# A change to a kernel

A Trainium2 kernel in raw Bass. Each change is traced through the code before it is run; then its result is given, and at the end why.

## The inputs

The reference program's inputs, by name, type and shape:

~~~text
x: float32 [4, 1024, 512]
cond_1024: float32 [4, 512]
L0_cond_ln_g: float32 [512]
L0_cond_ln_b: float32 [512]
L0_cond_Wg: float32 [512, 512]
L0_cond_bg: float32 [512]
L0_cond_Wb: float32 [512, 512]
L0_cond_bb: float32 [512]
L0_cond_Wqkv: float32 [1536, 512]
L0_cond_bqkv: float32 [1536]
L0_cond_Wp: float32 [512, 512]
L0_cond_bp: float32 [512]
L0_cond_W1: float32 [2048, 512]
L0_cond_b1: float32 [2048]
L0_cond_W2: float32 [512, 2048]
L0_cond_b2: float32 [512]
~~~

## The kernel

This version passes the check below. Parts that the changes do not touch are left out, as marked.

~~~python
from contextlib import ExitStack
import concourse.bass as bass
from concourse import mybir
ALU = mybir.AluOpType
ACT = mybir.ActivationFunctionType
AX = mybir.AxisListType
F32 = mybir.dt.float32
FR = mybir.dt.float32r
F16 = mybir.dt.float16
BF16 = mybir.dt.bfloat16
EPS = 1e-05
SPLIT = [(0, 0), (0, 1), (1, 0)]
# ... lines 13 to 62 left out
def conditioned_attention(nc, x, cond, ln_g, ln_b, Wg, bg, Wb, bb, Wqkv, bqkv, Wp, bp, out):
    B, N, D = x.shape
    HD = 32
    H = D // HD
    DC = D // 128
    NV = B * H
    NT = B * N // 128
    ITERS = NV // 4
    PAIRS = NT // 2
    LEAD = N // 256 + 1
    QW = N // 4
# ... lines 74 to 85 left out
    gb_d = nc.dram_tensor("gain_bias_scratch", [PAIRS, 2, D], F32, kind="Internal").ap()
# ... lines 87 to 93 left out
    with ExitStack() as ctx:
        def sb(name, shape, dt=F32):
            return ctx.enter_context(nc.sbuf_tensor(name, shape, dt))
        def sem(name):
            return ctx.enter_context(nc.semaphore(name))
        ps_st = ctx.enter_context(nc.psum_tensor("ps_st", [128, 3, 512], F32))
        ps_a = ctx.enter_context(nc.psum_tensor("ps_a", [128, 2, 512], F32))
        ps_o = ctx.enter_context(nc.psum_tensor("ps_o", [128, 512], F32))
        ps_s = ctx.enter_context(nc.psum_tensor("ps_s", [128, 512], F32))
        ps_w = ctx.enter_context(nc.psum_tensor("ps_w", [128, 512], F32))
# ... lines 104 to 108 left out
        bqk_s = sb("bqk_s", [128, DC, 3])
        bv_s = sb("bv_s", [128, D])
        bp_s = sb("bp_s", [128, D])
        gq_s = sb("gq_s", [128, 2, D])
# ... lines 113 to 121 left out
        o_stage = sb("o_stage", [128, 2, 512])
        sum_t = sb("sum_t", [128, 4, N // 128])
        rcp_t = sb("rcp_t", [128, 4, N // 128])
        x_tile = sb("x_tile", [128, 2, D])
        h_tile = sb("h_tile", [128, 2, D])
        bn_t = sb("bn_t", [128, 2, 6])
        mv_t = sb("mv_t", [128, 2, 2])
        std_t = sb("std_t", [128, 2, 2])
# ... lines 130 to 132 left out
        att_t = sb("att_t", [128, 2, DC, 128])
        scale_t = sb("scale_t", [128, 2, DC, 128])
        res_t = sb("res_t", [128, 2, D])
        oT_s = sb("oT_s", [128, 2, 2, DC, 128], FR)
        h1_t = sb("h1_t", [128, 2, D])
        y_t = sb("y_t", [128, 2, D])
        obn_t = sb("obn_t", [128, 2, 6])
        omv_t = sb("omv_t", [128, 2, 2])
        ostd_t = sb("ostd_t", [128, 2, 2])
# ... lines 142 to 147 stand in the diff
        q_rows = qkT_s[:].rearrange("p a b n -> p (a b) n").bitcast(F32)
        acc = [x_tile[:, 0, :], x_tile[:, 1, :], h_tile[:, 0, :], h_tile[:, 1, :]] + [q_rows[:, t, :] for t in range(4)]
# ... lines 150 to 156 left out
        fin_nb = p32[:, 2, 192:200]
        id_ready = sem("id_ready")
# ... lines 159 to 164 stand in the diff
        w_turned = sem("w_turned")
        w_high = sem("w_high")
# ... lines 167 to 172 stand in the diff
        qk_in = [sem(f"qk_in{s}") for s in range(4)]
        v_in = [sem(f"v_in{s}") for s in range(4)]
# ... lines 175 to 190 left out
        gq_in = sem("gq_in")
        ln_stat = sem("ln_stat")
        ln_pool = sem("ln_pool")
# ... lines 194 to 257 left out
        def need(eng, semaphore, value):
            if not isinstance(value, int) or value > 0:
                eng.wait_ge(semaphore, value)
        wqkv_rows = Wqkv.rearrange("(j c) d -> c j d", c=3)
        chunks = [("g", 0, c, Wg[c * 128:(c + 1) * 128, :]) for c in range(DC)]
        chunks += [("g", 1, c, Wb[c * 128:(c + 1) * 128, :]) for c in range(DC)]
# ... lines 264 to 272 stand in the diff
        ST_AFTER[0:3] = [12 - 16, 15 - 16, 14 - 16]
        ST_BANK_WIDE = [0, 1] * 8
        ST_AFTER_WIDE = [r - 2 for r in range(16)]
        A_LEAD = 16 + 8 + 1
# ... lines 277 to 289 left out
        def ring_plan(mode):
            plan, users, order = {}, {}, 0
            for n in range(68):
                s, pos = n // 17, n % 17
                k, ahead, item = RING_PLACE[pos]
                bank = BARE_BANK[n] if mode == "bare" else WIDE_BANK[n] if mode == "tiles" else (A_LEAD + n) % 2
# ... lines 296 to 304 left out
        BARE_BANK = [1, 0] + [2, 1, 0] * 17 + [1, 0] * 4 + [2] + [1, 0] * 3
        WIDE_BANK = [3, 1, 0] * 7 + [1, 0] + [3, 1, 0] * 15
# ... lines 307 to 311 left out
        def ring_uses(i, s, k, mode):
            base = A_LEAD + 68 * i
            return [(i + (s + ahead) // 4, (s + ahead) % 4, item, base + order, bank, base + user + 1,
                     2 * (i - FIRST_OUTS) + (0 if fill < 0 else fill) + ONE if fill else 0)
                    for ahead, item, order, bank, user, fill in RING_PLAN[mode].get((s, k), [])]
        def evacuated(stages, step):
            stage = stages.get(step - 1)
            return stage[0] if stage and (stage[1] == 1 or stage[0] < 2) else None
        TAKEN_AT = {step: fill for fill, step in EVACUATED.items()}
        TAKEN_BARE = {step: fill for fill, step in EVACUATED_BARE.items()}
        SUM_SLOT = [3, 7]
# ... lines 323 to 330 stand in the diff
            return turned[pair % 2] if lead else turned[0]
        def lead_done(pair, fill):
# ... lines 333 to 335 left out
        def bank_of(fill, lead):
            return LEAD_BANK[fill] if lead else ps_w[:]
# ... lines 338 to 341 left out
        FIN_BANK = [ps_st[:, 0, :], ps_st[:, 1, :], ps_st[:, 2, :], ps_a[:, 0, :], ps_a[:, 1, :], ps_w[:], ps_s[:], ps_o[:]]
        RING_ALL = max(use[3] for s in range(4) for k in range(8) for use in ring_uses(LAST, s, k, "last")) + 1
        A_BANK = [ps_a[:, 0, :], ps_a[:, 1, :], ps_w[:], ps_st[:, 2, :]]
        block = ctx.enter_context(nc.Block())
        @block.sync
        def _(sp):
            def load_gain(dst, dst_sem, pair):
# ... lines 349 to 378 stand in the diff
                return part.rearrange("b t p c n -> (b t p) c n")
            def load_x(pair, a):
                sp.dma_start(x_tile[:, a, :], x_rows[bass.ds((2 * pair + a) * 128, 128), :]).then_inc(x_in[a], 16)
            def store_rows(pair, fill, lead=False):
# ... lines 383 to 385 left out
                for part in range(2):
                    dst = qk_pairs[2 * w + part, bass.ds(pair // per, 1), bass.ds(pair % per, 1), :, 2 * half:2 * half + 2, :]
                    sp.dma_start(dst.rearrange("b t p c n -> (b t p) c n"),
# ... lines 389 to 412 left out
            def store_att(v, s):
                slot = s % 2
# ... lines 415 to 418 left out
            def store_sums(v, s):
                slot = s % 2
# ... lines 421 to 445 left out
            def load_acc(t):
                if t == 0:
                    sp.wait_ge(tile_mm, 8 * PAIRS)
                T = 2 * END + t
                sp.dma_start(acc[t], x_rows[T * 128:(T + 1) * 128, :]).then_inc(acc_in[t // 4], 16)
            def load_pre(t):
# ... lines 452 to 459 left out
                sp.dma_start(att_t[:, a, 0:DC - 1], at_tile(att_tiles, 2 * END + t)[:, 0:DC - 1]).then_inc(pre_in[a], 16)
                per = N // 128
                T = 2 * END + t
                part = rcp_tiles[T // per:T // per + 1, T % per:T % per + 1, :, 0:DC - 1]
                for s in range(4):
                    sp.dma_start(scale_t[32 * s:32 * s + 32, a, 0:DC - 1],
                                 part[:, :, s].rearrange("b t c n -> (b t) c n").to_broadcast([32, DC - 1, 128])
                                 ).then_inc(pre_in[a], 16)
            def store_fin(v, s):
                slot = s % 2
                sp.wait_ge(end_normed, s + 1)
# ... lines 471 to 485 stand in the diff
                    store_v(p, a, late=2)
# ... lines 487 to 489 left out
                sp.wait_ge(qk_out[s], 64 * (LEAD - 1) + ONE)
# ... lines 491 to 497 stand in the diff
                store_v(LEAD - 2, a, late=2)
# ... lines 499 to 508 left out
            def iteration(i, tiles, norms, outs, first=False, last=False, gather=False, late=True, keep=False):
                pair = i - FIRST_OUTS
                for s in range(4):
                    u = 4 * i + s
                    for k in range(8):
                        step = 8 * s + k
                        if step == 0:
                            if norms:
                                sp.wait_ge(ln_pool, 8 * (i + LEAD + 1))
# ... lines 518 to 520 left out
                            wait_pairs(i + LEAD if tiles else PAIRS)
# ... lines 522 to 581 left out
            for half in range(2):
                sp.wait_ge(fin_normed, half + 1)
                for e in range(2):
                    sp.dma_start(fin_t[3 * HD:4 * HD, e * QW + half * 128:e * QW + half * 128 + 128],
                                 o_stage[HD * e:HD * e + HD, 1, half * 128:half * 128 + 128]).then_inc(fin_in[half], 16)
# ... lines 587 to 594 left out
        def _(pe):
            f_ident = ident[:]
            def split_product(dst, left, right, count=range(12)):
                for n in count:
# ... lines 599 to 627 stand in the diff
                    if lead:
                        before = LEAD_BEFORE[fill]
                        if before >= 0 or pair > 0:
                            pe.wait_ge(tile_ev, lead_done(pair + before // 8, before % 8) + PAIR_BEFORE)
# ... lines 632 to 638 stand in the diff
                    return
                if fill == 2 and part == 0 and lo == 0:
                    pe.wait_ge(tile_ev, (lead_done(pair, 1) if lead else 8 * pair + 2) + PAIR_BEFORE)
                hT = turned_of(pair, lead)
                if fill < 6:
                    w, chunk = (fill - 2) // 2, 2 * (fill % 2) + part
                    for n in range(2 * lo, 2 * hi):
                        d, (lp, rp) = n // 3, SPLIT[n % 3]
                        mm = pe.matmul(bank[:, part * 256:(part + 1) * 256],
                                       wqkv_s[:, lp, w, d, chunk * 128:(chunk + 1) * 128], hT[:, rp, d, :],
                                       start=(n == 0), stop=(n == 11))
                else:
                    tokens = slice((fill - 6) * 128, (fill - 5) * 128)
                    mm = split_product(bank, hT[:, :, :, tokens], wqkv_s[:, :, 2], range(6 * part + lo, 6 * part + hi))
                if part == 1 and hi == 6:
                    mm.then_inc(tile_mm, 1)
            def out_part(pair, a, part, lo=0, hi=6):
# ... lines 656 to 659 left out
                mm = split_product(ps_w[:], oT_s[:, a], wp_s[:], range(6 * part + lo, 6 * part + hi))
                if part == 1 and hi == 6:
                    mm.then_inc(out_projected, 1)
# ... lines 663 to 685 left out
            def weighted(g, s, k, near=False):
# ... lines 687 to 694 left out
                for e in range(4):
                    mm = pe.matmul(ps_o[HD * e:HD * e + HD, 0:QW], v_head[:, s, k, :], p_of(s, near)[:, k, e * QW:(e + 1) * QW],
# ... lines 697 to 699 left out
            def chain_sum(g, s, h, near=False):
# ... lines 701 to 704 left out
                for n, slab in enumerate(slabs):
# ... lines 706 to 711 left out
                    for e in range(4):
                        mm = pe.matmul(ps_s[HD * e:HD * e + HD, 0:QW], root_s[:], p_of(s, near)[:, slab, e * QW:(e + 1) * QW],
                                       start=(h == 0 and n == 0), stop=(h == 1 and slab == SUM_SLOT[1]))
                mm.then_inc(sum_done, 1)
            def slab_sums(g, s, j):
# ... lines 717 to 719 left out
                for k in (2 * j, 2 * j + 1):
                    for e in range(4):
                        mm = pe.matmul(ps_s[HD * e:HD * e + HD, 0:QW], root_s[:], p_of(s, False)[:, k, e * QW:(e + 1) * QW],
                                       start=(k == 0), stop=(k == 7))
                if j % 2:
                    mm.then_inc(sum_done, 1)
            def fin_part(n):
                t = FIN_ORDER[n]
                pe.wait_ge(fin_lo, t % 2 + 1)
                rows = slice(t * 128, (t + 1) * 128)
                for m, (left, rp) in enumerate(((fin_high, 0), (fin_high, 1), (fin_low, 0))):
                    mm = pe.matmul(FIN_BANK[n], left[:, rows], wp_s[:, rp, DC - 1, :], start=False, stop=(m == 2))
                mm.then_inc(fin_projected, 1)
            def pre_part(t):
# ... lines 734 to 737 left out
                    pe.wait_ge(pre_added, t)
                for n in range(9):
# ... lines 740 to 756 stand in the diff
                    a_item(0, v, item, m, m % 2, m - 1)
                if step in LEAD_STAGE:
# ... lines 759 to 867 left out
            for n, t in enumerate(FIN_ORDER):
# ... lines 869 to 876 left out
                pe.matmul(FIN_BANK[n], f_ident, acc[t], start=True, stop=False)
            for m in range(2, 8):
# ... lines 879 to 898 stand in the diff
                if fill < 2:
                    nc.scalar.activation(turned_of(pair, lead)[:, 0, :, fill * 128:(fill + 1) * 128],
                                         bank.rearrange("p (c n) -> p c n", c=DC), ACT.Copy).then_inc(tile_hi, 1)
                    return
                w, half = (fill - 2) // 2, fill % 2
                act.wait_ge(qk_out[half], 64 * pair + (0 if lead else 32 * w) + ONE)
                for c in range(2):
                    high = nc.scalar.activation(qk_slot(fill, 0, lead)[:, c * 256:(c + 1) * 256], bank[:, c * 256:(c + 1) * 256],
                                                ACT.Identity, bias=bqk_s[:, 2 * half + c, w:w + 1])
                high.then_inc(tile_hi, 1)
            def out_high(pair, a):
                act.wait_ge(out_normed, 2 * pair + a + 1 + OUT_BEFORE)
                act.wait_ge(out_projected, 2 * (pair - 1) + a + 1 + OUT_BEFORE)
                nc.scalar.activation(oT_s[:, a, 0], att_t[:, a], ACT.Copy).then_inc(out_hi, 1)
            def take_out(v, s, end=False):
# ... lines 914 to 916 left out
                nc.scalar.activation(o_stage[:, s % 2, 0:QW], ps_o[:, 0:QW], ACT.Copy).then_inc(o_taken, 1)
            def store_att(v, s):
                act.wait_ge(o_taken, v + 1)
                for e in range(4):
                    nc.scalar.dma_start(att_heads[bass.ds(v, 1), e].rearrange("v d n -> (v d) n"),
                                        o_stage[HD * e:HD * e + HD, s % 2, 0:QW]).then_inc(att_out[s % 2], 16)
            def take_sums(v, s):
                act.wait_ge(sum_done, 2 * v + 2)
                nc.scalar.activation(o_stage[:, s % 2, QW:2 * QW], ps_s[:, 0:QW], ACT.Copy).then_inc(s_taken, 1)
            def pre_split(t):
# ... lines 927 to 931 left out
                nc.scalar.activation(oT_s[:, t % 2, 0, 0:DC - 1], att_t[:, t % 2, 0:DC - 1], ACT.Copy).then_inc(pre_high, 1)
            def exps(i, step, paired, tiles, behind, chained):
# ... lines 934 to 939 left out
                elif paired and not chained and k % 4 == 2:
                    freed, count = pair_added, 2 * v + 2 * FIRST_BARE + half + 1
                for e in range(2):
                    act.wait_ge(st_ready, n + e + 1)
                    if e == 0:
                        need(act, freed, count)
                    nc.scalar.activation(p_of(step // 8, tiles)[:, k, e * 512:(e + 1) * 512], ps_st[:, (ST_BANK_WIDE if tiles else ST_BANK)[2 * k + e], :], ACT.Exp
# ... lines 947 to 957 stand in the diff
                pair = i - FIRST_OUTS
                tiles, last = mode == "tiles", mode == "last"
                for step in range(32):
                    s, k = step // 8, step % 8
                    fill = TAKEN_AT.get(step) if tiles else None
# ... lines 963 to 965 left out
                    if first and step < 2:
                        tile_high(LEAD, step)
                    paired = not last or s < 2
                    if joining and step == 8:
                        act.wait_ge(tile_mm, 8 * PAIRS)
# ... lines 971 to 996 left out
            for half in range(2):
                act.wait_ge(fin_normed, half + 1)
                for e in range(2, 4):
                    nc.scalar.dma_start(fin_t[3 * HD:4 * HD, e * QW + half * 128:e * QW + half * 128 + 128],
                                        o_stage[HD * e:HD * e + HD, 1, half * 128:half * 128 + 128]).then_inc(fin_in[half], 16)
            for half in range(2):
                for slot in range(2):
                    act.wait_ge(att_out[slot], ATT_LAST + 64 * (1 - slot))
                act.wait_ge(fin_in[half], 64)
                parts = [rows.rearrange("p (e h n) -> p e h n", h=2, n=128)[:, :, half] for rows in (fin_high, fin_t)]
                nc.scalar.activation(parts[0], parts[1], ACT.Copy).then_inc(fin_hi, 1)
            for n, t in enumerate(FIN_ORDER):
                if n in ACT_TILES:
                    act.wait_ge(fin_scaled, ACT_TILES.index(n) + 1)
                    nc.scalar.activation(acc[t], FIN_BANK[n], ACT.Identity, scale=fin_std[:, n, 1:2], bias=fin_nb[:, n:n + 1])
                    nc.scalar.activation(fin_copy[ACT_TILES.index(n)], FIN_BANK[n], ACT.Copy).then_inc(fin_act, 1)
        @block.vector
        def _(dve):
# ... lines 1015 to 1052 stand in the diff
                    dve.wait_ge(tile_hi, 6 * pair + fill + 1)
                    high, low = (turned_of(pair, lead)[:, e, :, fill * 128:(fill + 1) * 128] for e in range(2))
                    V.tensor_tensor(low, bank.rearrange("p (c n) -> p c n", c=DC), high.bitcast(F32), ALU.subtract
                                    ).then_inc(tile_ev, 1)
                elif fill < 6:
                    w, half = (fill - 2) // 2, fill % 2
                    dve.wait_ge(tile_hi, 6 * pair + fill + 1)
                    for c in range(2):
                        cols = slice(c * 256, (c + 1) * 256)
                        rest = V.scalar_tensor_tensor(out=qk_slot(fill, 1, lead)[:, cols], in0=bank[:, cols],
# ... lines 1063 to 1066 left out
                else:
# ... lines 1068 to 1070 left out
                    V.tensor_tensor(v_parts[:, a, :, :], bank.rearrange("p (h d) -> p h d", h=H),
                                    bv_s[:].rearrange("p (h d) -> p h d", h=H), ALU.add).then_inc(tile_ev, 1)
# ... lines 1073 to 1094 left out
            def end_norm(v, s):
                dve.wait_ge(o_taken, v + 1)
                dve.wait_ge(s_taken, v + 1)
                rows, sums = o_stage[:, s % 2, 0:QW], o_stage[:, s % 2, QW:2 * QW]
# ... lines 1099 to 1101 left out
            def last_norm():
# ... lines 1103 to 1105 left out
                for half in range(2):
                    cols = slice(half * 128, half * 128 + 128)
                    V.reciprocal(fin_rcp[:, cols], ps_s[:, cols]).then_inc(fin_chain, 1)
                for half in range(2):
                    cols = slice(half * 128, half * 128 + 128)
# ... lines 1111 to 1122 left out
            def fin_rows(n):
                t = FIN_ORDER[n]
                dve.wait_ge(fin_pow, n // 2 + 1)
                if n in ACT_TILES:
                    V.tensor_tensor(fin_nb[:, n:n + 1], fin_std[:, n, 0:1], fin_std[:, n, 1:2], ALU.mult).then_inc(fin_scaled, 1)
                    return
                V.scalar_tensor_tensor(out=acc[t], in0=FIN_BANK[n], scalar=fin_std[:, n, 0:1], in1=gq_s[:, 0, :],
                                       op0=ALU.add, op1=ALU.mult).then_inc(fin_chain, 1)
                done = 6 + n - sum(m < n for m in ACT_TILES)
                dve.wait_ge(fin_chain, done)
                V.scalar_tensor_tensor(out=acc[t], in0=acc[t], scalar=fin_std[:, n, 1:2], in1=FIN_BANK[n],
                                       op0=ALU.mult, op1=ALU.add).then_inc(fin_y, 1)
            def ring_item(s, item, m, bank):
                dve.wait_ge(a_ready, m + 1)
                V.tensor_reduce(half_max[:, s % 2, item:item + 1], A_BANK[bank], AX.X, ALU.max).then_inc(a_used, 1)
            def ring_row(g, s, m, bank):
                dve.wait_ge(a_ready, m + 1)
                need(dve, row_in[s % 2], 64 * g + 32 * (s // 2))
                row = A_BANK[bank][0:8, 0:128]
                V.tensor_copy(max_rows[:, s % 2, 0, :], row).then_inc(max_chain, 1)
                dve.wait_ge(max_chain, 12 * g + 3 * s + 2)
                V.tensor_tensor(max_rows[:, s % 2, 1, :], row, max_rows[:, s % 2, 0, :].bitcast(F32), ALU.subtract
                                ).then_inc(max_chain, 1)
                dve.wait_ge(max_chain, 12 * g + 3 * s + 3)
                dve.sem_inc(a_used, 1)
            def max_negated(g, s, m_last):
                dve.wait_ge(a_used, m_last + 1)
                V.tensor_reduce(neg_max[:, s % 2, :], half_max[:, s % 2, :].rearrange("p (t h) -> p t h", h=2), AX.X, ALU.max,
# ... lines 1151 to 1163 stand in the diff
                    v, item = lead_item(m)
                    if item == 16:
# ... lines 1166 to 1168 left out
                    if (v, item) == (0, 15):
                        max_negated(0, 0, m)
# ... lines 1171 to 1178 stand in the diff
                for s in range(4):
                    for k in range(8):
                        step = 8 * s + k
                        uses = ring_uses(i, s, k, mode)
                        def ring(some):
                            for g, sa, item, m, bank, *_ in some:
                                if item == 16:
                                    ring_row(g, sa, m, bank)
# ... lines 1187 to 1247 left out
        def _(pool):
            G = nc.gpsimd
            for semaphore in start_at_one:
                pool.sem_inc(semaphore, ONE)
# ... lines 1252 to 1257 stand in the diff
            G.memset(ident[:], 0.0).then_inc(id_zero, 1)
            pool.wait_ge(id_zero, 1)
            G.affine_select(out=ident[:], in_=ident[:], compare_op=ALU.not_equal, fill=1.0, base=0,
                            pattern=[[-1, 128]], channel_multiplier=1).then_inc(id_ready, 1)
            pool.wait_ge(id_ready, 1)
            for a in range(2):
                pool.sem_inc(y_out[a], 16)
            def power(mv, std, chain):
                G.tensor_tensor(std[:, 1:2], mv[:, 1:2], eps_s[:, 0:1], ALU.add)
                pool.drain()
                G.tensor_tensor(std[:, 1:2], std[:, 1:2], minus_half[:, 0:1], ALU.pow).then_inc(chain, 1)
                pool.drain()
            def norm_scale(pair, a):
                pool.wait_ge(ln_stat, 2 * pair + a + 1)
                need(pool, tile_mm, 8 * (pair - 1) + a + 1)
                power(mv_t[:, a, :], std_t[:, a, :], ln_pool)
                G.tensor_scalar(h_tile[:, a, :], x_tile[:, a, :], mv_t[:, a, 0:1], std_t[:, a, 1:2], ALU.subtract, ALU.mult
                                ).then_inc(ln_pool, 1)
            def norm_gain(pair, a):
                h = h_tile[:, a, :]
                pool.wait_ge(ln_pool, 8 * pair + 4 * a + 2)
                pool.wait_ge(gq_in, 16 * pair + 16)
                G.tensor_tensor(h, h, gq_s[:, 0, :], ALU.mult).then_inc(ln_pool, 1)
# ... lines 1281 to 1310 left out
            def pre_norm(t):
                pool.wait_ge(pre_in[t % 2], 80 * (t // 2) + 80)
                rows = att_t[:, t % 2, 0:DC - 1]
                G.tensor_tensor(rows, rows, scale_t[:, t % 2, 0:DC - 1], ALU.mult).then_inc(pre_normed, 1)
            def pre_rest(t):
                pool.wait_ge(pre_high, t + 1)
                both = oT_s[:, t % 2, :, 0:DC - 1]
# ... lines 1318 to 1351 left out
            def fin_power(m):
                pool.wait_ge(fin_stat, 2 * m + 2)
                both = slice(2 * m, 2 * m + 2)
# ... lines 1355 to 1357 left out
                G.tensor_tensor(fin_std[:, both, 1], fin_std[:, both, 1], minus_half[:], ALU.pow).then_inc(fin_pow, 1)
            def fin_last(n, taken, count):
                t = FIN_ORDER[n]
                if n in ACT_TILES:
                    pool.wait_ge(fin_act, taken)
                    G.tensor_tensor(acc[t], acc[t], gq_s[:, 0, :], ALU.mult).then_inc(fin_pool, 1)
                    pool.wait_ge(fin_pool, count + 1)
                    G.tensor_tensor(acc[t], acc[t], fin_copy[ACT_TILES.index(n)], ALU.add).then_inc(fin_pool, 1)
# ... lines 1366 to 1368 left out
                G.tensor_tensor(acc[t], acc[t], gq_s[:, 1, :], ALU.add).then_inc(fin_ready, 1)
            def pair_add(g, s, j, near=False):
# ... lines 1371 to 1378 left out
                    pool.wait_ge(pv_done, total + 2 * h + 2)
                G.tensor_tensor(p[:, 4 * h + 3, :], p[:, 4 * h + 2 - j % 2, :], p[:, 4 * h + 3, :], ALU.add).then_inc(pair_added, 1)
# ... lines 1381 to 1394 stand in the diff
                    out_scale(pair, 1, count)
                else:
# ... lines 1397 to 1465 left out
~~~

## The check

Each version is built for the chip and then run in the instruction-level simulator with its race detector on. The run must end, and the outputs must be finite and agree with the reference within bounds. A version can fail by a data race, a semaphore race, a deadlock, NaN or inf, wrong values, a read of memory that it has not written, or a refusal by the build. The simulator fills memory that was never written with NaN and refuses most reads of bytes that still belong to an earlier tile.

## Change 1, to the kernel above

~~~diff
--- before.py
+++ after.py
@@ -142,6 +142,7 @@
         att_rows = att_t[:].rearrange("p a c n -> p a (c n)")
         small4 = [att_rows[0:4, 0, :], att_rows[0:4, 1, :], h1_t[0:4, 0, :], res_t[0:4, 0, :], res_t[0:4, 1, :]]
         condT = sb("condT", [128, DC, 4])
+        one_row = o_stage[0:1, 0, 0:128]
         with nc.sbuf_tensor("wqkv_s", [128, 2, 3, DC, 512], FR) as wqkv_s:
             pass
         p_far = sb("p_far", [128, SLOTS, 1024])
@@ -159,6 +160,10 @@
         ones_set = sem("ones_set")
         id_zero = sem("id_zero")
         s_small = sem("s_small")
+        s_cond = sem("s_cond")
+        s_bqk = sem("s_bqk")
+        gain_spread = sem("gain_spread")
+        gain_copied = sem("gain_copied")
         s_bias = sem("s_bias")
         bv_ready = sem("bv_ready")
         raw_in = [sem(f"raw_in{r}") for r in range(8)]
@@ -167,6 +172,7 @@
         w_low = sem("w_low")
         cond_turned = sem("cond_turned")
         cond_ready = sem("cond_ready")
+        one_set = sem("one_set")
         mod_ready = sem("mod_ready")
         gain_chain = sem("gain_chain")
         gain_stored = sem("gain_stored")
@@ -264,9 +270,12 @@
         chunks += [("w", w, c, wqkv_rows[w, c * 128:(c + 1) * 128, :]) for w in range(3) for c in range(DC)]
         chunks += [("p", 0, c, Wp[c * 128:(c + 1) * 128, :]) for c in range(DC)]
         NG = 2 * DC
+        W_AHEAD = {2: (14, 15), 3: (16, 17), 4: (18, 19), 6: (20, 21)}
+        W_AFTER = (22, 23)
+        W_HALF = {2: 4, 4: 8, 6: 12}
         p_rows = p32[:].rearrange("p a (b n) -> p (a b) n", n=512)
         raw_slot = [p_rows[:, 8 + r, :] for r in range(8)]
-        bias_stage = [buf[:].rearrange("p a d -> p (a d)")[:, 0:3 * D // 2] for buf in (h_tile, y_t)]
+        bias_stage = [buf[:].rearrange("p a d -> p (a d)")[:, 0:3 * D // 2] for buf in (h1_t, y_t)]
         modT = p_rows[:, 0:8, :]
         ST_BANK = [0, 1, 2] * 5 + [1]
         ST_AFTER = [r - 3 for r in range(15)] + [13]
@@ -323,8 +332,9 @@
         FIRST_BARE = 4 * LAST_TILES
         def p_of(v, near):
             return p32 if near or v % 2 == 0 else p_far
-        W_BANK = [ps_st[:, 0, :], ps_st[:, 1, :], ps_st[:, 2, :], ps_s[:]]
-        LEAD_BANK = W_BANK + [ps_st[:, 0, :], ps_st[:, 1, :], ps_w[:], ps_o[:]]
+        W_BANK = ([ps_st[:, 0, :], ps_st[:, 1, :], ps_st[:, 2, :], ps_s[:]] * 3 + [ps_w[:], ps_o[:]] * 4
+                  + [ps_a[:, 0, :], ps_a[:, 1, :]] * 2)
+        LEAD_BANK = W_BANK[0:4] + [ps_st[:, 0, :], ps_st[:, 1, :], ps_w[:], ps_o[:]]
         LEAD_BEFORE = [4 - 8, 5 - 8, 2 - 8, 3 - 8, 0, 1, 6 - 8, 7 - 8]
         turned = [hT_s[:], oT_s[:].rearrange("p a e c n -> p (a e c n)").rearrange("p (e c n) -> p e c n", e=2, c=DC)]
         def turned_of(pair, lead):
@@ -349,30 +359,19 @@
                 src = gb_d[bass.ds(pair, 1), :, :].rearrange("a c d -> a (c d)")
                 sp.dma_start(dst[:].rearrange("p c d -> p (c d)"),
                              src.to_broadcast([128, 2 * D])).then_inc(dst_sem, 16)
-            for r in range(8):
-                sp.dma_start(raw_slot[r], chunks[r][3]).then_inc(raw_in[r], 16)
-            sp.dma_start(small4[0], cond).then_inc(s_small, 16)
-            for slot, row in ((1, ln_g), (2, ln_b), (3, bg), (4, bb)):
-                sp.dma_start(small4[slot], row.rearrange("(a d) -> a d", a=1).to_broadcast([4, D])
-                             ).then_inc(s_small, 16)
-            sp.dma_start(bp_s[:], bp.rearrange("(a d) -> a d", a=1).to_broadcast([128, D])).then_inc(s_bias, 16)
-            for half in range(2):
-                sp.dma_start(bias_stage[half], bqkv.rearrange("(h d) -> h d", h=2)[half:half + 1].to_broadcast(
-                    [128, 3 * D // 2])).then_inc(s_bias, 16)
-            sp.dma_start(bqk_s[:], bqkv.rearrange("(c p w) -> p c w", p=128, w=3)).then_inc(s_bias, 16)
+            def load_chunk(c):
+                if c >= 8:
+                    sp.wait_ge(w_turned, c - 7)
+                sp.dma_start(raw_slot[c % 8], chunks[c][3]).then_inc(raw_in[c % 8], 16)
+            for c in range(4):
+                load_chunk(c)
             for a in range(2):
                 sp.dma_start(x_tile[:, a, :], x_rows[a * 128:(a + 1) * 128, :]).then_inc(x_in[a], 16)
-            for c in range(8, len(chunks)):
-                sp.wait_ge(w_turned, c - 7)
-                sp.dma_start(raw_slot[c % 8], chunks[c][3]).then_inc(raw_in[c % 8], 16)
-                if c == 17:
-                    sp.wait_ge(gain_chain, 5)
-                    batches = gb_d.rearrange("(b r) c d -> r b c d", b=B)
-                    for r in range(PAIRS // B):
-                        sp.dma_start(batches[r], res_t[0:4, :, :]).then_inc(gain_stored, 16)
-                if c == 20:
-                    sp.wait_ge(gain_stored, 16 * (PAIRS // B))
-                    load_gain(gq_s, gq_in, 0)
+            for c in range(4, 8):
+                load_chunk(c)
+            sp.dma_start(bqk_s[:], bqkv.rearrange("(c p w) -> p c w", p=128, w=3)).then_inc(s_bqk, 16)
+            for c in range(8, 14):
+                load_chunk(c)
             def at_tile(tiles, T):
                 per = N // 128
                 part = tiles[bass.ds(T // per, 1), bass.ds(T % per, 1)]
@@ -471,15 +470,28 @@
                 for e in range(4):
                     sp.dma_start(fin_t[HD * s:HD * s + HD, e * QW:(e + 1) * QW], o_stage[HD * e:HD * e + HD, slot, 0:QW]
                                  ).then_inc(att_out[slot], 16)
-            sp.wait_ge(ln_pool, 8)
-            load_gain(gq_s, gq_in, 1)
+            sp.wait_ge(ln_pool, 4)
             for a in range(2):
                 load_x(1, a)
-            with sp.Fori(0, LEAD - 2) as p:
+            for c in range(14, 20):
+                load_chunk(c)
+            sp.wait_ge(gain_chain, 3)
+            batches = gb_d.rearrange("(b r) c d -> r b c d", b=B)
+            for r in range(PAIRS // B):
+                sp.dma_start(batches[r], res_t[0:4, :, :]).then_inc(gain_stored, 16)
+            for half in range(2):
+                sp.dma_start(bias_stage[half], bqkv.rearrange("(h d) -> h d", h=2)[half:half + 1].to_broadcast(
+                    [128, 3 * D // 2])).then_inc(s_bias, 16)
+            sp.dma_start(bp_s[:], bp.rearrange("(a d) -> a d", a=1).to_broadcast([128, D])).then_inc(s_bias, 16)
+            for c in range(20, 24):
+                load_chunk(c)
+            for p in range(LEAD - 2):
                 for fill in range(2, 6):
                     store_rows(p, fill, lead=True)
                 sp.wait_ge(ln_pool, 8 * p + 16)
-                load_gain(gq_s, gq_in, p + 2)
+                if p + 2 == LEAD - 1:
+                    sp.wait_ge(gain_stored, 16 * (PAIRS // B))
+                    load_gain(gq_s, gq_in, p + 2)
                 for a in range(2):
                     load_x(p + 2, a)
                 for a in range(2):
@@ -491,7 +503,6 @@
             load_stacks(0, 0)
             load_stacks(1, 1)
             sp.wait_ge(ln_pool, 8 * LEAD)
-            load_gain(gq_s, gq_in, LEAD)
             for a in range(2):
                 load_x(LEAD, a)
             for a in range(2):
@@ -599,29 +610,51 @@
                     c, (lp, rp) = n // 3, SPLIT[n % 3]
                     mm = pe.matmul(dst, left[:, lp, c, :], right[:, rp, c, :], start=(n == 0), stop=(n == 11))
                 return mm
+            def turn_chunk(c):
+                pe.wait_ge(raw_in[c % 8], 16 * (c // 8 + 1))
+                if 4 <= c < NG + 4:
+                    pe.wait_ge(w_high, c - 3)
+                elif c == NG + 4:
+                    pe.wait_ge(cond_ready, 1)
+                elif c in (20, 21):
+                    pe.wait_ge(gain_copied, 2)
+                elif c > NG + 5:
+                    pe.wait_ge(w_low, c - 1 - NG)
+                for d in range(DC):
+                    mm = pe.transpose(W_BANK[c][:, d * 128:(d + 1) * 128], raw_slot[c % 8][:, d * 128:(d + 1) * 128], f_ident)
+                mm.then_inc(w_turned, 1)
+            def gain_product(c):
+                m, part = c // DC, c % DC
+                cols = slice(part * 128, (part + 1) * 128)
+                if part == 0:
+                    pe.wait_ge(s_small, 64)
+                    pe.wait_ge(cond_ready, 1)
+                pe.wait_ge(w_high, c + 1)
+                pe.matmul(ps_a[0:4, m, cols], f_ident[0:4, 0:4], small4[3 + m][:, cols], start=True, stop=False)
+                for d in range(DC):
+                    mm = pe.matmul(ps_a[0:4, m, cols], condT[:, d, :], modT[:, m * DC + d, cols], start=False, stop=(d == DC - 1))
+                if part == DC - 1:
+                    mm.then_inc(mod_ready, 1)
+            def gain_rows(m):
+                pe.wait_ge(gain_chain, 2 + m)
+                pe.wait_ge(one_set, 1)
+                pe.matmul(ps_a[:, m, :], one_row, small4[3 + m][0:1], start=True, stop=True).then_inc(gain_spread, 1)
             pe.wait_ge(id_ready, 1)
-            for c in range(len(chunks)):
-                pe.wait_ge(raw_in[c % 8], 16 * (c // 8 + 1))
-                if c >= 4:
-                    if c - 4 < NG:
-                        pe.wait_ge(w_high, c - 3)
-                    else:
-                        pe.wait_ge(w_low, c - 3 - NG)
-                bank = W_BANK[c % 4]
-                for d in range(DC):
-                    mm = pe.transpose(bank[:, d * 128:(d + 1) * 128], raw_slot[c % 8][:, d * 128:(d + 1) * 128], f_ident)
-                mm.then_inc(w_turned, 1)
-                if c == NG - 1:
-                    pe.wait_ge(s_small, 80)
-                    for d in range(DC):
-                        mm = pe.transpose(ps_w[:, d * 4:d * 4 + 4], small4[0][:, d * 128:(d + 1) * 128], f_ident[0:4, 0:4])
-                    mm.then_inc(cond_turned, 1)
-                    pe.wait_ge(cond_ready, 1)
-                    for m in range(2):
-                        for d in range(DC):
-                            mm = pe.matmul(ps_a[0:4, m, :], condT[:, d, :],
-                                           modT[:, m * DC + d, :], start=(d == 0), stop=(d == DC - 1))
-                    mm.then_inc(mod_ready, 1)
+            pe.wait_ge(s_cond, 16)
+            for d in range(DC):
+                mm = pe.transpose(ps_w[:, d * 4:d * 4 + 4], small4[0][:, d * 128:(d + 1) * 128], f_ident[0:4, 0:4])
+            mm.then_inc(cond_turned, 1)
+            for c in range(NG):
+                turn_chunk(c)
+                if c > 0:
+                    gain_product(c - 1)
+            gain_product(NG - 1)
+            gain_rows(0)
+            for c in (8, 9):
+                turn_chunk(c)
+            gain_rows(1)
+            for c in (10, 11):
+                turn_chunk(c)
             def stage(pair, fill, part, lead=False, lo=0, hi=6):
                 bank = bank_of(fill, lead)
                 if part == 0 and lo == 0:
@@ -632,7 +665,7 @@
                     else:
                         pe.wait_ge(tile_ev, 8 * pair + fill + PAIR_BEFORE)
                 if fill < 2:
-                    pe.wait_ge(ln_pool, 8 * pair + 4 * fill + 4)
+                    pe.wait_ge(ln_pool, 7 + fill if lead and isinstance(pair, int) and pair == 0 else 8 * pair + 4 * fill + 4)
                     for d in range(DC):
                         mm = pe.transpose(bank[:, d * 128:(d + 1) * 128], h_tile[:, fill, d * 128:(d + 1) * 128], f_ident)
                     mm.then_inc(tile_mm, 1)
@@ -740,17 +773,28 @@
                     c, (lp, rp) = n // 3, SPLIT[n % 3]
                     mm = pe.matmul(ps_w[:], oT_s[:, t % 2, lp, c, :], wp_s[:, rp, c, :], start=(n == 0), stop=(n == 8))
                 mm.then_inc(pre_projected, 1)
-            pe.wait_ge(w_low, len(chunks) - NG)
             for a in range(2):
+                pe.wait_ge(w_low, a + 1)
                 stage(0, a, 0, lead=True)
+            for c in (12, 13):
+                turn_chunk(c)
             for p in range(LEAD - 1):
                 for fill in range(2, 7):
+                    if p == 0 and fill in W_HALF:
+                        pe.wait_ge(w_low, W_HALF[fill])
                     for part in range(2):
                         stage(p, fill, part, lead=True)
+                    if p == 0:
+                        for c in W_AHEAD.get(fill, ()):
+                            turn_chunk(c)
                 for a in range(2):
                     stage(p + 1, a, 0, lead=True)
+                if p == 0:
+                    for c in W_AFTER:
+                        turn_chunk(c)
                 for part in range(2):
                     stage(p, 7, part, lead=True)
+            pe.wait_ge(w_low, len(chunks) - NG)
             for step in range(LEAD_STEPS):
                 for m in range(*LEAD_SPAN.get(step, (0, 0))):
                     v, item = lead_item(m)
@@ -879,20 +923,30 @@
                 fin_part(m)
         @block.scalar
         def _(act):
-            for c in range(len(chunks)):
+            nc.scalar.dma_start(small4[0], cond).then_inc(s_cond, 16)
+            for slot, row in ((3, bg), (4, bb), (1, ln_g), (2, ln_b)):
+                nc.scalar.dma_start(small4[slot], row.rearrange("(a d) -> a d", a=1).to_broadcast([4, D])
+                                    ).then_inc(s_small, 16)
+            def chunk_high(c):
                 kind, w, part, _ = chunks[c]
                 act.wait_ge(w_turned, c + 1)
-                bank = W_BANK[c % 4].rearrange("p (c n) -> p c n", c=DC)
                 if kind == "g":
                     dst = modT[:, w * DC:(w + 1) * DC, part * 128:(part + 1) * 128]
                 else:
                     dst = (wqkv_s[:, 0, w] if kind == "w" else wp_s[:, 0])[:, :, part * 128:(part + 1) * 128]
-                nc.scalar.activation(dst, bank, ACT.Copy).then_inc(w_high, 1)
-                if c == NG - 1:
-                    act.wait_ge(cond_turned, 1)
-                    nc.scalar.activation(condT[:].rearrange("p c n -> p (c n)"), ps_w[:, 0:4 * DC], ACT.Copy
-                                         ).then_inc(cond_ready, 1)
-            act.wait_ge(s_bias, 64)
+                nc.scalar.activation(dst, W_BANK[c].rearrange("p (c n) -> p c n", c=DC), ACT.Copy).then_inc(w_high, 1)
+            def gain_copy(m):
+                act.wait_ge(gain_spread, m + 1)
+                nc.scalar.activation(gq_s[:, m, :], ps_a[:, m, :], ACT.Copy).then_inc(gain_copied, 1)
+            act.wait_ge(cond_turned, 1)
+            nc.scalar.activation(condT[:].rearrange("p c n -> p (c n)"), ps_w[:, 0:4 * DC], ACT.Copy).then_inc(cond_ready, 1)
+            for c in range(10):
+                chunk_high(c)
+            for m in range(2):
+                gain_copy(m)
+            for c in (10, 11):
+                chunk_high(c)
+            act.wait_ge(s_bqk, 16)
             def tile_high(pair, fill, lead=False):
                 bank = bank_of(fill, lead)
                 act.wait_ge(tile_mm, lead_done(pair, fill) if lead else 8 * pair + fill + 1)
@@ -947,11 +1001,20 @@
                                          ).then_inc(exp_done, 1)
             for a in range(2):
                 tile_high(0, a, lead=True)
+            for c in (12, 13):
+                chunk_high(c)
             for p in range(LEAD - 1):
-                for fill in range(2, 6):
-                    tile_high(p, fill, lead=True)
+                for fill in range(2, 7):
+                    if fill < 6:
+                        tile_high(p, fill, lead=True)
+                    if p == 0:
+                        for c in W_AHEAD.get(fill, ()):
+                            chunk_high(c)
                 for a in range(2):
                     tile_high(p + 1, a, lead=True)
+                if p == 0:
+                    for c in W_AFTER:
+                        chunk_high(c)
             for fill in range(2, 6):
                 tile_high(LEAD - 1, fill, lead=True)
             def iteration(i, mode, outs, first=False, more=False, joining=False):
@@ -1015,38 +1078,47 @@
             V = nc.vector
             V.memset(root_s[:], ROOT)
             V.memset(k_stack[96:98, :, :].bitcast(F32), 1.0).then_inc(ones_set, 1)
-            dve.wait_ge(s_bias, 64)
-            for half in range(2):
-                V.tensor_copy(bv_s[:, half * 256:(half + 1) * 256],
-                              bias_stage[half].rearrange("p (d w) -> p d w", w=3)[:, :, 2]).then_inc(bv_ready, 1)
             def stats(rows, bn, mv, done):
                 V.bn_stats(bn, rows)
                 dve.drain()
                 V.bn_aggr(mv, bn).then_inc(done, 1)
             def tile_stats(pair, a):
                 dve.wait_ge(x_in[a], 16 * pair + 16)
-                need(dve, ln_pool, 8 * (pair - 1) + 4 * a + 4)
+                need(dve, ln_pool, 8 if isinstance(pair, int) and pair == 1 else 8 * (pair - 1) + 4 * a + 4)
                 stats(x_tile[:, a, :], bn_t[:, a, :], mv_t[:, a, :], ln_stat)
             for a in range(2):
                 tile_stats(0, a)
-            dve.wait_ge(s_small, 80)
-            dve.wait_ge(mod_ready, 1)
-            V.tensor_tensor(small4[0], ps_a[0:4, 0, :], small4[3], ALU.add).then_inc(gain_chain, 1)
-            V.tensor_tensor(small4[4], ps_a[0:4, 1, :], small4[4], ALU.add).then_inc(gain_chain, 1)
-            dve.wait_ge(gain_chain, 2)
-            V.tensor_tensor(small4[3], small4[0], small4[1], ALU.mult).then_inc(gain_chain, 1)
-            V.tensor_tensor(small4[2], small4[0], small4[2], ALU.mult).then_inc(gain_chain, 1)
-            dve.wait_ge(gain_chain, 4)
-            V.tensor_tensor(small4[4], small4[4], small4[2], ALU.add).then_inc(gain_chain, 1)
-            for c in range(NG, len(chunks)):
+            def chunk_low(c):
                 kind, w, part, _ = chunks[c]
                 dve.wait_ge(w_high, c + 1)
-                bank = W_BANK[c % 4].rearrange("p (c n) -> p c n", c=DC)
                 both = wqkv_s[:, :, w] if kind == "w" else wp_s[:]
                 rows = slice(part * 128, (part + 1) * 128)
-                V.tensor_tensor(both[:, 1, :, rows], bank, both[:, 0, :, rows].bitcast(F32), ALU.subtract
-                                ).then_inc(w_low, 1)
-            dve.wait_ge(bv_ready, 2)
+                V.tensor_tensor(both[:, 1, :, rows], W_BANK[c].rearrange("p (c n) -> p c n", c=DC), both[:, 0, :, rows].bitcast(F32),
+                                ALU.subtract).then_inc(w_low, 1)
+            dve.wait_ge(s_small, 64)
+            dve.wait_ge(mod_ready, 1)
+            V.tensor_tensor(small4[3], ps_a[0:4, 0, :], small4[1], ALU.mult).then_inc(gain_chain, 1)
+            V.tensor_tensor(small4[2], ps_a[0:4, 0, :], small4[2], ALU.mult).then_inc(gain_chain, 1)
+            dve.wait_ge(ln_pool, 2)
+            for a in range(2):
+                V.tensor_scalar(h_tile[:, a, :], x_tile[:, a, :], mv_t[:, a, 0:1], std_t[:, a, 1:2], ALU.subtract, ALU.mult
+                                ).then_inc(ln_pool, 1)
+            dve.wait_ge(mod_ready, 2)
+            dve.wait_ge(gain_chain, 2)
+            V.tensor_tensor(small4[4], ps_a[0:4, 1, :], small4[2], ALU.add).then_inc(gain_chain, 1)
+            for m, op in ((0, ALU.mult), (1, ALU.add)):
+                dve.wait_ge(gain_spread, m + 1)
+                for a in range(2):
+                    dve.wait_ge(ln_pool, 3 + 2 * m + a)
+                    V.tensor_tensor(h_tile[:, a, :], h_tile[:, a, :], ps_a[:, m, :], op).then_inc(ln_pool, 1)
+            for c in range(8, 12):
+                chunk_low(c)
+            def value_bias():
+                dve.wait_ge(s_bias, 48)
+                for half in range(2):
+                    V.tensor_copy(bv_s[:, half * 256:(half + 1) * 256],
+                                  bias_stage[half].rearrange("p (d w) -> p d w", w=3)[:, :, 2]).then_inc(bv_ready, 1)
+                dve.wait_ge(bv_ready, 2)
             def take(pair, fill, lead=False):
                 bank = bank_of(fill, lead)
                 if fill < 2:
@@ -1151,13 +1223,24 @@
                                 negate=True).then_inc(max_chain, 1)
             for a in range(2):
                 take(0, a, lead=True)
+            for c in (12, 13):
+                chunk_low(c)
+            dve.wait_ge(s_bqk, 16)
             for p in range(LEAD - 1):
                 for a in range(2):
                     tile_stats(p + 1, a)
                 for fill in range(2, 7):
+                    if p == 0 and fill == 6:
+                        value_bias()
                     take(p, fill, lead=True)
+                    if p == 0:
+                        for c in W_AHEAD.get(fill, ()):
+                            chunk_low(c)
                 for a in range(2):
                     take(p + 1, a, lead=True)
+                if p == 0:
+                    for c in W_AFTER:
+                        chunk_low(c)
                 take(p, 7, lead=True)
             for step in range(LEAD_STEPS):
                 for m in range(*LEAD_SPAN.get(step, (0, 0))):
@@ -1171,8 +1254,8 @@
                 fill = evacuated(LEAD_STAGE, step)
                 if fill is not None:
                     take(LEAD - 1, fill, lead=True)
-                if step in (2, 5):
-                    tile_stats(LEAD, step // 3)
+                if step in (4, 5):
+                    tile_stats(LEAD, step - 4)
             def iteration(i, mode, norms, outs, first=False, late=True, closing=False, joining=False):
                 pair = i - FIRST_OUTS
                 tiles, last = mode == "tiles", mode == "last"
@@ -1252,6 +1335,8 @@
             pool.sem_inc(tile_ev, PAIR_BEFORE)
             for semaphore in (out_normed, out_lo, out_projected):
                 pool.sem_inc(semaphore, OUT_BEFORE)
+            pool.sem_inc(gq_in, 16 * (LEAD - 1))
+            G.memset(one_row, 1.0).then_inc(one_set, 1)
             G.memset(minus_half[:], -0.5)
             G.memset(eps_s[:], EPS)
             G.memset(zero_s[:], 0.0)
@@ -1381,14 +1466,17 @@
             def norm(pair, a):
                 norm_scale(pair, a)
                 norm_gain(pair, a)
-            pool.wait_ge(bv_ready, 2)
             for a in range(2):
-                norm(0, a)
+                pool.wait_ge(ln_stat, a + 1)
+                power(mv_t[:, a, :], std_t[:, a, :], ln_pool)
+            pool.wait_ge(gain_copied, 2)
             with pool.Fori(0, LEAD - 1) as p:
                 for a in range(2):
                     norm(p + 1, a)
+            pool.sem_inc(gq_in, 16)
             for a in range(2):
                 norm(LEAD, a)
+            pool.wait_ge(bv_ready, 2)
             def finish_late(pair, part):
                 count = 10 * pair + 5 + ONE
                 if part == 0:
~~~

### Trace

**Step 1, hunks in order.**
- Setup: `one_row` aliases `o_stage[0:1, 0, 0:128]`. Added semaphores: `s_cond`, `s_bqk`, `gain_spread`, `gain_copied`, `one_set`.
- Tables: `W_AHEAD`, `W_AFTER`, `W_HALF`. `bias_stage[0]` moves from `h_tile` to `h1_t`. `W_BANK` becomes 24 entries.
- SP: loads are reordered through `load_chunk`. Gain stores and bias loads move later. The lead loop is unrolled with one `load_gain`.
- PE: `turn_chunk`, `gain_product`, `gain_rows`; chunks 12 to 23 are woven into the lead stages; the `ln_pool` wait for pair 0 is new.
- ACT: small loads, `chunk_high`, `gain_copy`.
- DVE: the normalisation of pair 0, `chunk_low`, `value_bias`; the steps of `tile_stats(LEAD)` change.
- Pool: `gq_in` is pre-credited, `one_row` is set, only `power` is done for pair 0, and the `bv_ready` wait moves.

**Step 2, chunk banks.** With DC = 4, chunks 0-7 are gain and bias weights, 8-19 are w, 20-23 are p. Banks: 0-11 cycle st0, st1, st2, ps_s; 12-19 alternate ps_w and ps_o; 20-23 alternate a0 and a1.
- c = 4..11 waits `w_high >= c - 3`, so chunk c-4 has been copied; 0-7 have no low part, so that is enough.
- c = 12 waits `cond_ready`, because ps_w held the turned cond. c = 13 is the first use of ps_o.
- c = 14 waits `w_low >= 5`, which is chunk 12. c = 19 waits 10, chunk 17. c = 22 waits 13, chunk 20.
- c = 20, 21 wait only `gain_copied >= 2`, which covers ACT. Does DVE still read ps_a? Its last reads raise `ln_pool` to 7 and 8, and PE had passed `7 + fill` in `stage(0, 1)` earlier in its own order. Both readers are covered.

**Step 3, lead stages against weights.** Fills 0 and 1 use st0 and st1 after `w_low` 1 and 2 (chunks 8, 9). Fills 2 and 3 need w = 0, chunks 8-11: `W_HALF[2]` = 4. Fills 4 and 5 need 12-15: 8. Fill 6 needs 16-19: 12, which also frees ps_w (chunk 18) and ps_o (chunk 19) for fills 6 and 7. The final wait for 16 precedes the ps_a items of the lead steps.

**Step 4, does a cycle form?** PE turns 12, 13, then does fill 2, 14, 15, fill 3, 16, 17, fill 4, 18, 19, fills 5 and 6, 20, 21, `stage(1, a)`, 22, 23, fill 7. ACT and DVE use the same order. SP's loads 14-19 need `w_turned` 7 to 12, met by chunks 0-11. Its `gain_chain` wait for 3 precedes the bias loads and needs no later SP work. Loads 20-23 need `w_turned` 13 to 16; chunk 15 comes straight after fill 2. DVE's `value_bias` waits `s_bias` 48: two halves and `bp_s`, three DMAs issued before load 20. Pair 0's qk wait is `64 * 0 + ONE`, with `ONE` supplied at the start; stores may follow. No cycle appears.

**Step 5, `ln_pool` for pair 0.** Pool's two `power` calls give 2. DVE waits 2, scales twice (4), multiplies twice (6), adds twice (8). Its waits `3 + 2 * m + a` run 3, 4, 5, 6, each the completion of the h_tile half it reads. SP overwrites x_tile at 4, after both scales. `tile_stats(1, a)` waits 8 before rewriting mv_t, and Pool waits `ln_stat` 3 before it raises 9. Two engines increment, but in sequence. Pool's `norm_scale(1, a)` also waits `tile_mm` for the transposes of h_tile.

**Step 6, gain arithmetic.** `gain_product(c)` waits `w_high >= c + 1` and adds bg or bb through the 4x4 identity, K = 4. Each of four column groups starts and stops before the next. Does a later `start` in the same bank harm an earlier group? The Trainium skill's PSUM page says that `first_mm` clears bits and not data, and earlier groups are complete. DVE overwrites `small4[3]` after `mod_ready` 1, past PE's read of bg; `small4[4]` after 2. The products equal (mod + bg) * ln_g and mod1 + bb + (mod + bg) * ln_b, as before. `gain_rows(m)` waits `gain_chain` 2 or 3, so DVE has left the bank. It broadcasts row 0, batch 0, by K = 1 with ones; `one_set` covers the memset.

**Step 7, `gq_in`.** The initial credit is 16(LEAD-1). Pairs 1 to LEAD-2 pass on it, using gq_s from ACT after `gain_copied` 2. These belong to batch 0, since N/256 = LEAD-1 pairs make a batch. Pair LEAD-1 needs 16·LEAD, met only by the whole DMA of `p + 2 == LEAD - 1`, issued after `ln_pool` 8(LEAD-1) and `gain_stored`. Pool then adds 16 for pair LEAD, still batch 1. The total matches the old LEAD+1 loads. An early crossing is excluded because Pool increments after it has met the DMA's wait.

**Step 8, aliases.** `bias_stage[0]` covers `h1_t[0:4, 0]`, which is `small4[2]`. SP loads it after `gain_chain` 3, whose last operation is the final read of `small4[2]`. y_t and h1_t are released to Pool by `bv_ready` 2. ACT reads `bqk_s` after `s_bqk`, and DVE waits on it too before fill 2. `one_row` is later overwritten by `o_stage` copies that follow PE products. Raw-slot reuse is gated by `w_turned`. The first-pair use of `ps_a` in SBUF terms adds no space beyond aliases.

**Step 9, do ACT and DVE meet in ps_a?** ACT: `act.wait_ge(gain_spread, m + 1)` then a copy from `ps_a[:, m, :]`. DVE: `dve.wait_ge(gain_spread, m + 1)` then two `tensor_tensor` reads of the same bank. Nothing orders the two. ACT first does chunks 8 and 9, so its copy of m = 0 may fall within DVE's two operations. The Trainium skill's PSUM page says that a ScalarE read beside a VectorE read of one bank and quadrant raises `PSUM_COLLISION` on silicon. Both accesses only read, so no byte depends on the order. Whether the check counts two readers as a conflict is not shown by the printed lines. This remains open, and is the main risk.

**Step 10, rest.** `tile_stats(LEAD)` at steps 4 and 5 gives a = 0, 1; its x load waits only `ln_pool` 8·LEAD. The unrolled `store_rows` and `store_v` take integers; their omitted bodies cannot be followed here. The added operands are legal: PE writes PSUM, and DVE takes one PSUM input per instruction.

**Step 11, weighing.** Values, counts and waits agree everywhere traced. The one blemish is the unordered pair of readers in ps_a, a real hazard on silicon, and a bank conflict if the detector counts reads against reads. An ordinary happens-before detector needs a write, so a pass is somewhat likelier. The riskiest new write is chunk 20 into ps_a, closed by `pe.wait_ge(ln_pool, 7 + fill ...)` with `gain_copied`. The forecast is a pass, with a data race as the alternative.

Verdict before the run: it passes the check (chance of passing: 62 in 100).

### Result

The version failed with a data race.

~~~text
PsumBankConflict: PSUM bank conflict (core 0): Activation READ(ps_a) and the earlier DVE READ(ps_a) both use PSUM bank 3, partitions 0-31, and nothing orders them: the earlier instruction is DVE instruction #13 and engine Activation is only synchronized with DVE instructions through #8.
Prior Instruction I-10968 : DVE TensorTensor wait:S[ln_pool]>=4 out=[dt.float32@h_tile_set+512:[[1024, 128], [1, 512]]] in=[dt.float32@h_tile_set+512:[[1024, 128], [1, 512]], dt.float32@ps_a_set:[[1024, 128], [1, 512]]] op=AluOpType.mult  update:S[ln_pool]++1
Current Instruction I-8550 : ACT Activation wait:S[gain_spread]>=1 out=[dt.float32@gq_s_set:[[1024, 128], [1, 512]]] in=[dt.float32@ps_a_set:[[1024, 128], [1, 512]], 0, 1, 0] func=ActivationFunctionType.Copy  update:S[gain_copied]++1
~~~

## Trying a fix

Step 9 found this fault: bank 3 holds `ps_a[:, 0, :]`; Activation I-8550 waits only for `gain_spread`, DVE I-10968 (#13) for `gain_spread` and `ln_pool`, while Activation knows DVE through #8. Ordering ACT after both DVE reads for each `m` would do; `ln_pool` 6 and 8 supply that.

~~~diff
--- before.py
+++ after.py
@@ -938,4 +938,5 @@
             def gain_copy(m):
                 act.wait_ge(gain_spread, m + 1)
+                act.wait_ge(ln_pool, 2 * m + 6)
                 nc.scalar.activation(gq_s[:, m, :], ps_a[:, m, :], ACT.Copy).then_inc(gain_copied, 1)
             act.wait_ge(cond_turned, 1)
~~~

Two powers and two scales bring `ln_pool` to 4; the DVE pairs bring it to 6 and 8, so each ACT copy follows both reads of its bank. DVE needs only PE and its own earlier work there, so no cycle forms. Pool's next increments follow `gain_copied` 2, so they cannot fill the count early. The main risk is a second fault hidden behind this one, likely in the reordered start-up or its left-out helpers; a pass is more likely. Chance of passing: 76 in 100.

The patched version passed the check.

The pass confirms that ordering each ACT copy after both DVE reads cures the conflict; it is no proof for a chip, where the patched version was not run. The one line serves `m = 0` and `m = 1`, though the run did not test them apart. It gives up the overlap of each copy with DVE's two reads, and ACT's chunks 10 and 11 now queue behind those reads as well. The kept `gain_spread` wait is redundant.

## Why change 1 failed

The rule comes from the message and from the Trainium skill's PSUM page: two engines on one bank and quadrant conflict when nothing orders them, reads against reads included. Before the change no such order was needed: DVE alone read the gain products in `ps_a`, and `gq_s` was filled by DMA.

A chip is exposed too. When the reads overlap, that page measures `PSUM_COLLISION` with status 1004, and mostly wrong data in the colliding readers.

The trace in hindsight. Step 9 found the exact pair and the missing order, and recalled the collision rule. It then went wrong with "Both accesses only read, so no byte depends on the order". The PSUM page says that colliding readers mostly get wrong data.

Step 11 built on this: "An ordinary happens-before detector needs a write". That was assumed. The printed check lists a data race and does not exempt two reads, and the PSUM page's rule includes them. With the printed waits, that made the race the better forecast.

Steps 2 and 5 hold on the deciding points: `ln_pool` reaches 8 by the stated counts, and chunks 20 and 21 are held behind both readers. Those waits protect `ps_a` from PE's later writes but do not order ACT against DVE. The patched version adds that order with the same count, at 6 and 8. Step 8's remark about "`ps_a` in SBUF terms" has no meaning, since `ps_a` is PSUM. The trace named no second fault, and the run showed none.

To carry over. When a change lets ScalarE and VectorE both read the same quadrant of a PSUM bank, look for a wait that orders the two readers. Without one, even two reads from different engines count as a conflict.
